# A change to a kernel

A Trainium2 kernel in raw Bass. Each change is traced through the code before it is run; then its result is given, and at the end why.

## The inputs

The reference program's inputs, by name, type and shape:

~~~text
x: float32 [2, 64, 1024]
ctx_4096: float32 [2, 1024, 1024]
L0_xattn_x1_scale: float32 [1]
L0_xattn_x1_zp: float32 [1]
L0_xattn_x2_scale: float32 [1]
L0_xattn_x2_zp: float32 [1]
L0_attn_wq: float32 [1024, 1024]
L0_attn_bq: float32 [1024]
L0_attn_wk: float32 [1024, 256]
L0_attn_bk: float32 [256]
L0_attn_wv: float32 [1024, 256]
L0_attn_bv: float32 [256]
L0_ffn_A: float32 [64, 16, 1024]
L0_ffn_B: float32 [64, 1024, 16]
L0_ffn_Wr: float32 [64, 1024]
L1_xattn_affine_w: float32 [16]
L1_xattn_affine_b: float32 [1]
L1_attn_Wq: float32 [1024, 1024]
L1_attn_Wk: float32 [1024, 256]
L1_attn_Wv: float32 [1024, 256]
L1_attn_Wo: float32 [1024, 1024]
L1_ffn_route_w: float32 [8, 1024]
L1_ffn_A: float32 [8, 16, 1024]
L1_ffn_Bw: float32 [8, 1024, 16]
~~~

## The kernel

This version passes the check below. Parts that the changes do not touch are left out, as marked.

~~~python
from contextlib import ExitStack
import numpy as np
import concourse.bass as bass
from concourse import mybir
F32 = mybir.dt.float32
BF16 = mybir.dt.bfloat16
U32 = mybir.dt.uint32
ALU = mybir.AluOpType
ACT = mybir.ActivationFunctionType
AX = mybir.AxisListType
P = 128
NB = 2
S = 64
D = 1024
KT = D // P
HALF = 512
H, KV, DH = 32, 8, 32
DKV = KV * DH
NPTS = 1024
NN = 16
TILES = NB * NPTS // P
# ... lines 22 to 26 left out
SCALING0 = 2.0
QMAX = 255.0
QMID = 128.0
MAGIC = 12582912.0
# ... lines 31 to 37 stand in the diff
C_ALL = 289
def shape_constants():
    c = np.zeros((P, C_ALL), np.float32)
    c[:, C_ID:C_ID + P] = np.eye(P, dtype=np.float32)
    half = DH // 2
    inv = (1.0 / np.float32(10000.0) ** (np.arange(half, dtype=np.float32) / np.float32(half))).astype(np.float32)
    pos = (np.arange(P) % S).astype(np.float32)
    ang = (pos[:, None] * inv[None, :]).astype(np.float32)
    c[:, C_COS:C_COS + DH] = np.tile(np.cos(ang), (1, 2))
    c[:, C_SIN:C_SIN + DH] = np.concatenate([-np.sin(ang), np.sin(ang)], axis=1)
    c[:, C_MASK:C_MASK + S] = np.where(np.arange(S)[None, :] <= pos[:, None], 0.0, MASKED)
    c[:, C_IOTA:C_IOTA + HI] = np.arange(HI)
    c[:, C_PCOL] = np.arange(P)
    f = np.arange(P) % S
    for b in range(NB):
        for j in range(4):
            c[:, C_SELJ + 4 * b + j] = (np.arange(P) // S == b) & (f % 4 == j)
    c[:, C_SELK:C_SELK + NN] = (f // 4)[:, None] == np.arange(NN)[None, :]
    return c
def build(nc, A, out):
    with ExitStack() as ctx:
        sems = {}
        def sem(name):
            if name not in sems:
                sems[name] = ctx.enter_context(nc.semaphore(name))
            return sems[name]
        def sb(name, shape, dt=F32):
            return ctx.enter_context(nc.sbuf_tensor(name, shape, dt))
        ring = sb("ring", [P, 4 * 2048])
        arc = sb("arc", [P, 8192])
        ard = sb("ard", [P, 8192])
        are = sb("are", [P, 12288])
        x = sb("x", [P, D])
        xn = sb("xn", [P, D])
        xnT = sb("xnT", [P, D])
        bufX = sb("bufX", [P, 2048])
        bufY = sb("bufY", [P, 2048])
        bufZ = sb("bufZ", [P, 1280])
        vsb = sb("vsb", [P, NB, DKV])
        hioh = sb("hioh", [P, TILES * NN, HI], BF16)
        knn_d = sb("knn_d", [P, NPTS])
        knn_rows = sb("knn_rows", [P, 2 * NPTS])
        wrT = sb("wrT", [P, KT, EXPERTS])
# ... lines 81 to 87 stand in the diff
        sden = sb("sden", [P, H])
        v8 = sb("v8", [P, 4, 8])
        idx = sb("idx", [P, TILES, NN], U32)
        lohi = sb("lohi", [P, P], U32)
        lof = sb("lof", [P, P])
        loT = sb("loT", [P, P], BF16)
        rt = sb("rt", [P, 6 * EXPERTS])
        tbl = bufZ[:, 0:192].rearrange("p (t c) -> p t c", t=3)
        tpart = sb("tpart", [P, 3, 64], BF16)
        wsel = sb("wsel", [P, 24])
        veps = sb("veps", [P, 1])
        bperm = sb("bperm", [P, 2 * HALF])
        onesr = bufY[0:1, 1536:1536 + P]
        xout = bufX[:, 0:D]
        ident = cst[:, C_ID:C_ID + P]
        cosb = cst[:, C_COS:C_COS + DH]
        sinb = cst[:, C_SIN:C_SIN + DH]
        maskb = cst[:, C_MASK:C_MASK + S]
# ... lines 106 to 108 left out
        r1, r2, d1, d2, ss = (sc2[:, i:i + 1] for i in range(5))
        dist_ps = ctx.enter_context(nc.psum_tensor("dist_ps", [P, NPTS], F32))
        bank = [dist_ps[:, 0:HALF], dist_ps[:, HALF:NPTS]] + [
            ctx.enter_context(nc.psum_tensor(f"bank{i}", [P, HALF], F32))[:, :] for i in range(2, 8)]
        c2 = arc[:, :].bitcast(BF16).rearrange("p (b k n) -> p b k n", b=NB, k=KT)
        BT = arc[:, :].rearrange("p (c n) -> p c n", c=KT)
        Wo = arc[:, :].rearrange("p (k n) -> p k n", k=KT)
        AT = ard[:, :].rearrange("p (k n) -> p k n", k=KT)
        Wq1 = ard[:, :].rearrange("p (k n) -> p k n", k=KT)
        W0 = are[:, :].rearrange("p (k n) -> p k n", k=KT)
        Wkv1 = are[:, 8192:12288].rearrange("p (k n) -> p k n", k=KT)
# ... lines 120 to 126 left out
        c1T = xnT[:, :].bitcast(BF16).rearrange("p (k b m) -> p k b m", k=KT, b=NB)
        xnTk = xnT[:, :].rearrange("p (k m) -> p k m", k=KT)
# ... lines 129 to 133 left out
        gcopy = [bufZ[:, 256 + HALF * i:256 + HALF * (i + 1)] for i in range(2)]
        masked = [bufX[:, HALF * i:HALF * (i + 1)] for i in range(4)]
# ... lines 136 to 143 left out
        w1T = knn_rows[:, 0:KT * (EXP1 + P)].rearrange("p (k n) -> p k n", k=KT)
        def layer_weights(l):
            if l == 0:
                return (lambda k, h: W0[:, k, h * HALF:(h + 1) * HALF], lambda k: W0[:, k, D:D + DKV],
                        lambda k: W0[:, k, D + DKV:D + 2 * DKV])
            return (lambda k, h: Wq1[:, k, h * HALF:(h + 1) * HALF], lambda k: Wkv1[:, k, 0:DKV],
# ... lines 150 to 157 left out
        def _(sp):
# ... lines 159 to 188 left out
            for i in range(4):
                sp.wait_ge(sem("c2_ready"), 5 + i)
                load(slot[i].rearrange("p (c n) -> p c n", c=2),
                     A["L0_ffn_A"].rearrange("(c k) r d -> (k r) c d", c=KT)[:, 2 * i:2 * i + 2, :], f"ld_a{i}")
# ... lines 193 to 200 left out
            def low_row(b):
# ... lines 202 to 205 left out
                load(LOb[b][0:1, :], lo_scratch[b].rearrange("p n -> (p n)").unsqueeze(0), f"row_done{b}")
# ... lines 207 to 214 left out
            load(Wo, A["L1_attn_Wo"].rearrange("(k p) n -> p k n", p=P), "ld_wo")
# ... lines 216 to 219 left out
        def _(pe):
            mm, tp = nc.tensor.matmul, nc.tensor.transpose
            def dist(t):
                b, u, n4 = t // 8, (t // 4) % 2, t % 4
                if t == 0:
                    pe.wait_ge(sem("ld_knn"), 8 * 16)
                if t:
                    pe.wait_ge(sem("dist_free"), t)
                q = knn_L[:, b, :].rearrange("r (u i n) -> r u n i", u=2, n=4)[:, u, n4, :]
                for h in range(2):
                    m = mm(bank[h][:, :], q, knn_R[:, b, h * HALF:(h + 1) * HALF], start=True, stop=True)
                m.then_inc(sem("dist_ready"), 1)
            def transpose_x(n):
                for h in range(2):
                    pe.wait_ge(sem("xn_ready"), 2 * NORM_OF[n] + h + 1)
                    for k in range(4 * h, 4 * h + 4):
                        m = tp(bank[2 + h][:, (k % 4) * P:(k % 4 + 1) * P], xn[:, k * P:(k + 1) * P], ident)
                    m.then_inc(sem("xnT_filled"), 1)
            def prep(g, bk):
# ... lines 239 to 243 left out
                for q in range(4):
                    if g < 16:
                        k, c = 2 * j + q // 2, q % 2
                        src = slot[s][:, c * D + k * P:c * D + (k + 1) * P]
                    else:
                        o = (g % 2) * HALF + q * P
                        src = permuted[(g - 16) // 2][:, o:o + P]
                    m = tp(bank[bk][:, q * P:(q + 1) * P], src, ident)
                m.then_inc(sem("prep_filled"), 1)
            def preps(first, n, banks):
                for i in range(n):
                    if i >= len(banks):
                        pe.wait_ge(sem("prep_evac"), first + i - len(banks) + 1)
                    prep(first + i, banks[i % len(banks)])
            def qkv(l, at):
                wq, wk, wv = layer_weights(l)
                groups = [(bank[4], lambda k: wq(k, 0), 0, HALF, "q_filled", "ld_wq"),
                          (bank[5], lambda k: wq(k, 1), HALF, HALF, "q_filled", "ld_wq"),
                          (bank[6][:, 0:DKV], wk, D, DKV, "k_filled", "ld_wk"),
                          (bank[7][:, 0:DKV], wv, D + DKV, DKV, "qkv_done", "ld_wv")]
                for g, (o, w, k0, n, filled, loaded) in enumerate(groups):
                    if l == 0:
                        mm(o, onesr[:, :], bias[:, k0:k0 + n], start=True, stop=False)
                    pe.wait_ge(sem(loaded), 16 * (l + 1))
                    for k in range(KT):
                        if (g, k) in at:
                            dist(at[g, k])
                        m = mm(o, xnTk[:, k, :], w(k), start=(l == 1 and k == 0), stop=(k == KT - 1))
                    m.then_inc(sem(filled), 1)
# ... lines 273 to 278 stand in the diff
                    pe.wait_ge(sem("ld_wr"), 16)
                    for k in range(KT):
                        m = tp(bank[4][:, k * EXPERTS:(k + 1) * EXPERTS], wrraw[:, k * P:(k + 1) * P],
                               ident[0:EXPERTS, 0:EXPERTS])
                    m.then_inc(sem("wrT_filled"), 1)
                    dist(7)
                    preps(*prep_a)
                    pe.wait_ge(sem("prep_evac"), prep_a[0] + prep_a[1])
                pe.wait_ge(sem("rope_done"), 3 * (l + 1))
                for h in range(2):
                    for c in range(4):
                        m = tp(bank[2 + h][:, c * P:(c + 1) * P], bufX[:, (4 * h + c) * P:(4 * h + c + 1) * P], ident)
                    m.then_inc(sem("qT_filled"), 1)
                for a in range(2):
                    m = tp(bank[6][:, a * P:(a + 1) * P], bufX[:, D + a * P:D + (a + 1) * P], ident)
                m.then_inc(sem("kT_filled"), 1)
                pe.wait_ge(sem("qkT_ready"), 3 * (l + 1))
                def scores(r):
                    for a in range(2):
                        for j in range(4):
                            for b in range(NB):
                                m = mm(bank[2 + r][S * b:S * b + S, (4 * a + j) * S:(4 * a + j + 1) * S],
                                       qT[32 * r:32 * r + 32, 4 * a + j, S * b:S * b + S],
                                       kTt[32 * r:32 * r + 32, a, S * b:S * b + S], start=True, stop=True)
                    m.then_inc(sem("scores_filled"), 1)
                def probs_transposed(r):
                    pe.wait_ge(sem("probs_ready"), 4 * l + r + 1)
                    for c in range(4):
                        m = tp(bank[2 + r][:, c * P:(c + 1) * P], bufY[:, r * HALF + c * P:r * HALF + (c + 1) * P], ident)
                    m.then_inc(sem("PT_filled"), 1)
                for r in range(3):
                    scores(r)
                if l == 0:
                    scores(3)
                    dist(8)
                    pe.wait_ge(sem("v_ready"), 4)
                    preps(*prep_b)
                    dist(9)
# ... lines 317 to 322 left out
                for r in range(4):
                    if r < 3:
                        probs_transposed(r + 1)
                    pe.wait_ge(sem("PT_ready"), 4 * l + r + 1)
                    for c in range(4):
                        g = 4 * (c // 2) + r
# ... lines 329 to 345 stand in the diff
                    for h in range(2):
                        m = mm(bank[4 + 2 * b + h][:, :], c1T[:, k, b, :], c2[:, b, k, h * HALF:(h + 1) * HALF],
                               start=(k == 0), stop=(k == KT - 1))
                if i % 4 == 3:
                    m.then_inc(sem("xattn0_filled"), 1)
            dist(2)
            transpose_x(1)
            pe.wait_ge(sem("xnT_ready"), 6)
# ... lines 354 to 360 stand in the diff
            pe.wait_ge(sem("xnT_ready"), 8)
            for k in range(KT):
                m = mm(bank[6][:, 0:EXPERTS], xnTk[:, k, :], wrT[:, k, :], start=(k == 0), stop=(k == KT - 1))
            m.then_inc(sem("route_filled"), 1)
            for h in range(2):
                for k in range(KT):
                    if k == 2:
                        dist(11 + h)
                    m = mm(bank[4 + h][:, :], xnTk[:, k, :], AT[:, k, h * HALF:(h + 1) * HALF],
                           start=(k == 0), stop=(k == KT - 1))
# ... lines 371 to 377 stand in the diff
                for c in range(4):
                    m = tp(bank[2 + h][:, c * P:(c + 1) * P], xn[:, (4 * h + c) * P:(4 * h + c + 1) * P], ident)
                m.then_inc(sem("hgT_filled"), 1)
# ... lines 381 to 388 stand in the diff
            pe.wait_ge(sem("lo_ready"), 2)
            tp(bank[0][:, P:2 * P], lof[:, :], ident).then_inc(sem("loT_filled"), 1)
            pe.wait_ge(sem("ld_f1"), 48)
            for h in range(2):
                for k in range(4):
                    m = tp(bank[2 + h][:, k * P:(k + 1) * P], a1raw[:, (4 * h + k) * P:(4 * h + k + 1) * P], ident)
                m.then_inc(sem("f1_filled"), 1)
            for h in range(2):
                pe.wait_ge(sem("perm_ready"), 9)
                for i in range(4):
                    m = tp(bank[4 + h][:, i * P:(i + 1) * P], permuted[8][:, (4 * h + i) * P:(4 * h + i + 1) * P], ident)
# ... lines 400 to 402 left out
            for hi in range(HI):
                m = mm(bank[6][:, 8 * hi:8 * hi + 8], xn[:, hi * LO:(hi + 1) * LO], wsel[:, 16:24], start=True, stop=True)
            m.then_inc(sem("table_filled"), 1)
            for k in range(KT):
                m = tp(bank[7][:, k * EXP1:(k + 1) * EXP1], rwraw[:, k * P:(k + 1) * P], ident[0:EXP1, 0:EXP1])
# ... lines 408 to 410 left out
            for g in range(TILES):
# ... lines 412 to 414 left out
                if g >= 4:
                    pe.wait_ge(sem("gather_copied") if g % 2 else sem("gather_masked"), g // 2 - 1)
                for kk in range(NN):
                    blk = (g % 8) * NN + kk
                    for part in range(3):
# ... lines 420 to 446 stand in the diff
            for k in range(KT):
                m = mm(bank[6][:, 0:EXP1 + P], xnTk[:, k, :], w1T[:, k, :], start=(k == 0), stop=(k == KT - 1))
            m.then_inc(sem("h1_filled"), 1)
            pe.wait_ge(sem("wh_ready"), 1)
            tp(bank[7][:, 0:P], xn[:, 0:P], ident).then_inc(sem("whT_filled"), 1)
            pe.wait_ge(sem("whT_ready"), 1)
            for h in range(2):
                mm(bank[4 + h][:, :], xnTk[:, 0, :], BT1[:, h * HALF:(h + 1) * HALF], start=True, stop=True)\
                    .then_inc(sem("ffn1_filled"), 1)
        @block.scalar
        def _(act):
            cp = nc.scalar.copy
# ... lines 459 to 462 left out
            def permute(u):
# ... lines 464 to 469 left out
                cp(permuted[u].rearrange("p (i k r) -> p i k r", i=8, k=8), src).then_inc(sem("perm_ready"), 1)
            def evac_preps(first, n, banks):
                for i in range(n):
                    g, bk = first + i, banks[i % len(banks)]
                    act.wait_ge(sem("prep_filled"), g + 1)
                    s, j = (g // 4) % 4, g % 4
                    if g < 16:
                        dst = AT[:, 2 * j:2 * j + 2, 256 * s:256 * s + 256]
                        src = bank[bk][:, :].rearrange("p (k n) -> p k n", k=2)
                    else:
                        dst = BT[:, 2 * s + j // 2, (j % 2) * HALF:(j % 2 + 1) * HALF]
                        src = bank[bk][:, :]
                    cp(dst, src).then_inc(sem("prep_evac"), 1)
            def attention(l, prep_a, prep_b):
                if prep_a:
                    act.wait_ge(sem("wrT_filled"), 1)
                    cp(wrT[:, :, :].rearrange("p k e -> p (k e)"), bank[4][:, :]).then_inc(sem("wrT_ready"), 1)
                    evac_preps(*prep_a)
                act.wait_ge(sem("qkv_done"), l + 1)
                for b in range(NB):
                    for dup in range(2):
                        cp(vsb[S * dup:S * dup + S, b, :], bank[7][S * b:S * b + S, 0:DKV]).then_inc(sem("v_ready"), 1)
                for h in range(2):
                    act.wait_ge(sem("qT_filled"), 2 * l + h + 1)
                    cp(bufZ[:, h * HALF:(h + 1) * HALF], bank[2 + h][:, :]).then_inc(sem("qkT_ready"), 1)
                act.wait_ge(sem("kT_filled"), l + 1)
                cp(bufZ[:, D:D + 2 * P], bank[6][:, 0:2 * P]).then_inc(sem("qkT_ready"), 1)
                def exponentials(r):
                    act.wait_ge(sem("scores_shifted"), 4 * l + r + 1)
                    p = bufY[:, r * HALF:(r + 1) * HALF]
                    nc.scalar.activation(p, p, ACT.Exp, scale=ATTN_SCALE).then_inc(sem("probs_ready"), 1)
                def evac_probs(r):
                    act.wait_ge(sem("PT_filled"), 4 * l + r + 1)
                    cp(bufX[:, r * HALF:(r + 1) * HALF], bank[2 + r][:, :]).then_inc(sem("PT_ready"), 1)
                exponentials(0)
                exponentials(1)
                if l == 0:
                    exponentials(2)
                    exponentials(3)
                    evac_preps(*prep_b)
                    for r in range(4):
                        evac_probs(r)
                else:
                    for r in range(2):
                        evac_probs(r)
                        exponentials(2 + r)
                    evac_probs(2)
                    evac_probs(3)
# ... lines 518 to 520 left out
            for i, n in enumerate(("L0_xattn_x1_scale", "L0_xattn_x1_zp", "L0_xattn_x2_scale", "L0_xattn_x2_zp")):
# ... lines 522 to 525 left out
            for n, (o, w) in (("L0_attn_bq", (0, D)), ("L0_attn_bk", (D, DKV)), ("L0_attn_bv", (D + DKV, DKV))):
                load(bufY[0:1, o:o + w], A[n].unsqueeze(0), "ld_bias")
# ... lines 528 to 531 left out
            for h in range(2):
                act.wait_ge(sem("xnT_filled"), h + 1)
                for b in range(NB):
                    src = bank[2 + h][:, :].rearrange("p (k m) -> p k m", k=4)[:, :, S * b:S * b + S]
                    cp(c1T[:, 4 * h:4 * h + 4, b, S * b:S * b + S], src).then_inc(sem("xnT_ready"), 1)
            for i in range(2, 8):
                scale_ctx(i)
            for b in range(NB):
                act.wait_ge(sem("xattn0_filled"), b + 1)
                o, s = S * b, S * (1 - b)
                for h in range(2):
                    nc.scalar.activation(bufX[o:o + S, h * HALF:(h + 1) * HALF], bank[4 + 2 * b + h][s:s + S, :],
                                         ACT.Copy, scale=sc2[s:s + S, 2:3]).then_inc(sem("colsum_ready"), 1)
            act.wait_ge(sem("xattn0_filled"), 2)
            def evac_stage(n):
                for h in range(2):
                    act.wait_ge(sem("xnT_filled"), 2 * n + h + 1)
                    cp(xnT[:, h * HALF:(h + 1) * HALF], bank[2 + h][:, :]).then_inc(sem("xnT_ready"), 1)
            evac_stage(1)
# ... lines 551 to 557 stand in the diff
            act.wait_ge(sem("route_top"), 1)
            nc.scalar.activation(rt[:, 256:320], rt[:, 0:64], ACT.Exp, bias=rstd[:, 2:3]).then_inc(sem("route_exp"), 1)
            for u in range(4, 8):
                permute(u)
            evac_preps(24, 8, (2, 3))
            for h in range(2):
                act.wait_ge(sem("hgT_filled"), h + 1)
                cp(xnT[:, h * HALF:(h + 1) * HALF], bank[2 + h][:, :]).then_inc(sem("hgT_ready"), 1)
# ... lines 566 to 569 left out
            cp(loT[:, :], bank[0][:, P:2 * P]).then_inc(sem("loT_ready"), 1)
            act.wait_ge(sem("dist_ready"), TILES)
            for h in range(2):
                act.wait_ge(sem("f1_filled"), h + 1)
                cp(w1T[:, 4 * h:4 * h + 4, EXP1:EXP1 + P], bank[2 + h][:, :].rearrange("p (k n) -> p k n", k=4))\
                    .then_inc(sem("f1_evac"), 1)
            act.wait_ge(sem("tile_done"), TILES)
            for h in range(2):
                act.wait_ge(sem("f1_filled"), h + 3)
# ... lines 579 to 585 stand in the diff
                cp(gcopy[p % 2], bank[3 + 2 * (p % 2)][:, :]).then_inc(sem("gather_copied"), 1)
            evac_stage(3)
# ... lines 588 to 594 stand in the diff
        @block.vector
        def _(dve):
            v = nc.vector
            chain = [0]
            def link(ins):
                chain[0] += 1
                ins.then_inc(sem("dve_chain"), 1)
# ... lines 602 to 609 stand in the diff
                for h in range(2):
                    c = slice(h * HALF, (h + 1) * HALF)
                    ins = v.tensor_scalar(xn[:, c], x[:, c], mv[:, 0:1], rstd[:, 0:1], ALU.subtract, ALU.mult)
                    if n:
                        ins.then_inc(sem("xn_ready"), 1)
                return ins
# ... lines 616 to 635 left out
            def high_parts(b):
                ib = idx[:, 8 * b:8 * b + 8, :].rearrange("p t k -> p (t k)")
                link(v.tensor_scalar(lohi[:, :], ib, 7, None, ALU.logical_shift_right))
                link(v.tensor_tensor(hioh[:, P * b:P * b + P, :], lohi[:, :].unsqueeze(2).to_broadcast([P, P, HI]),
                                     iota8.unsqueeze(1).to_broadcast([P, P, HI]), ALU.is_equal))
            def onehot(q):
                b, c = q // 4, q % 4
                dve.wait_ge(sem("lo_bcast"), q + 1)
                a = LOb[b][:, 4096 * c:4096 * c + 4096]
                v.tensor_scalar(a, a, pcol, None, ALU.is_equal).then_inc(sem("onehot_ready"), 1)
            def round_ctx(i):
                dve.wait_ge(sem("ctx_scaled"), i + 1)
                v.tensor_scalar(slot[i % 4], slot[i % 4], QMAX, MAGIC, ALU.min, ALU.add).then_inc(sem("ctx_rounded"), 1)
            def rope(src, lo, g):
                hd, nr = DH // 2, src.shape[1] // (g * DH)
                ps = src.rearrange("p (r j d) -> p r j d", j=g, d=DH)
                flat, prod = bufX[:, lo:lo + nr * g * DH], bufZ[:, lo:lo + nr * g * DH]
                dst = flat.rearrange("p (j r d) -> p r j d", j=g, d=DH)
                a = prod.rearrange("p (j r d) -> p r j d", j=g, d=DH)
                def table(t, w):
                    return t.unsqueeze(1).unsqueeze(1).to_broadcast([P, nr, g, w])
                v.tensor_tensor(a, ps, table(cosb, DH), ALU.mult)
                v.tensor_tensor(dst[:, :, :, 0:hd], ps[:, :, :, hd:DH], table(sinb[:, 0:hd], hd), ALU.mult)
                link(v.tensor_tensor(dst[:, :, :, hd:DH], ps[:, :, :, 0:hd], table(sinb[:, hd:DH], hd), ALU.mult))
                v.tensor_tensor(flat, flat, prod, ALU.add).then_inc(sem("rope_done"), 1)
            def attention(l, mid, late):
                for h in range(2):
                    dve.wait_ge(sem("q_filled"), 2 * l + h + 1)
                    rope(bank[4 + h], h * HALF, 4)
                    for t in mid[h]:
                        neighbours(t)
                dve.wait_ge(sem("k_filled"), l + 1)
                rope(bank[6][:, 0:DKV], D, 1)
                for t in mid[2]:
                    neighbours(t)
                smv = smx[:, :].rearrange("p (a r j) -> p r a j", a=2, r=4)
                sdv = sden[:, :].rearrange("p (a r j) -> p r a j", a=2, r=4)
                for r in range(4):
                    dve.wait_ge(sem("scores_filled"), 4 * l + r + 1)
                    ps = bank[2 + r][:, :].rearrange("p (c m) -> p c m", c=8)
                    pd = bufY[:, r * HALF:(r + 1) * HALF].rearrange("p (c m) -> p c m", c=8)
                    mx = rt[:, 8 * r:8 * r + 8]
                    if l:
                        link(v.tensor_tensor(pd, ps, maskb.unsqueeze(1).to_broadcast([P, 8, S]), ALU.add))
                        ps = pd
                    link(v.tensor_reduce(mx, ps, AX.X, ALU.max))
                    v.tensor_tensor(pd, ps, mx.unsqueeze(2).to_broadcast([P, 8, S]), ALU.subtract)\
                        .then_inc(sem("scores_shifted"), 1)
                if late:
                    neighbours(late[0])
                    low_parts(0)
                    high_parts(0)
                for r in range(4):
                    dve.wait_ge(sem("probs_ready"), 4 * l + r + 1)
                    ins = v.tensor_reduce(sdv[:, r], bufY[:, r * HALF:(r + 1) * HALF].rearrange("p (a j m) -> p a j m", a=2, j=4),
                                          AX.X, ALU.add)
                link(ins)
# ... lines 693 to 708 stand in the diff
            link(v.tensor_scalar(pts[:, 2, :], left[:, 2, :], -0.5, None, ALU.mult))
            link(v.tensor_copy(ptp[:, 0], pts[:, :, :]))
            link(v.tensor_tensor(left[:, :, :], pts[:, :, :], ptp[:, 0], ALU.subtract))
            link(v.tensor_copy(ptp[:, 1], left[:, :, :]))
# ... lines 713 to 716 left out
            def quantiser():
                dve.wait_ge(sem("ld_scal"), 64)
                v.reciprocal(sc2[:, 0:1], s1).then_inc(sem("scal_ready"), 1)
                v.reciprocal(sc2[:, 1:2], s2).then_inc(sem("scal_ready"), 1)
                v.tensor_scalar(sc2[:, 2:3], z1, -1.0, QMID, ALU.mult, ALU.add).then_inc(sem("scal_ready"), 1)
                v.tensor_scalar(sc2[:, 3:4], z2, -1.0, QMID, ALU.mult, ALU.add).then_inc(sem("scal_ready"), 1)
                v.tensor_tensor(sc2[:, 4:5], s1, s2, ALU.mult).then_inc(sem("scal_ready"), 1)
                dve.wait_ge(sem("scal_ready"), 5)
            dve.wait_ge(sem("ld_x"), 16)
            statistics(0)
            link(statistics(1))
            link(normalise(0, quantiser))
            link(v.tensor_scalar(xn[:, :], xn[:, :], r1, z1, ALU.mult, ALU.add))
# ... lines 730 to 740 stand in the diff
            link(v.tensor_tensor(wsel[:, 0:16], cst[:, C_SELK:C_SELK + NN], scal[:, 4:20], ALU.mult))
# ... lines 742 to 750 stand in the diff
                for h in range(2):
                    dve.wait_ge(sem("colsum_ready"), 2 * b + h + 1)
                    ins = v.scalar_tensor_tensor(out=bufX[o:o + S, D + h * HALF:D + (h + 1) * HALF],
                                                 in0=bank[4 + 2 * b + h][o:o + S, :], scalar=sc2[o:o + S, 7:8],
                                                 in1=bufX[o:o + S, h * HALF:(h + 1) * HALF], op0=ALU.add, op1=ALU.add)
                    if b:
                        link(ins)
                        xs = x[:, h * HALF:(h + 1) * HALF]
                        link(v.scalar_tensor_tensor(out=xs, in0=bufX[:, D + h * HALF:D + (h + 1) * HALF], scalar=ss,
                                                    in1=xs, op0=ALU.mult, op1=ALU.add))
                        ins = statistics(h)
            link(ins)
# ... lines 763 to 773 stand in the diff
            link(v.tensor_copy(s, bank[6][:, 0:EXPERTS]))
            link(v.max(v8[:, 2, :], s))
            link(v.match_replace(s1_, v8[:, 2, :], s, LOWEST))
            v.tensor_scalar(rstd[:, 2:3], v8[:, 2, 0:1], -1.0, None, ALU.mult).then_inc(sem("route_top"), 1)
# ... lines 778 to 782 left out
            link(v.tensor_tensor(G, ex, sel, ALU.mult))
            link(v.tensor_reduce(sc2[:, 9:10], G, AX.X, ALU.add))
            link(v.reciprocal(sc2[:, 10:11], sc2[:, 9:10]))
            link(v.tensor_scalar(sc2[:, 11:12], sc2[:, 10:11], SCALING0, None, ALU.mult))
            for h in range(2):
# ... lines 788 to 790 left out
                v.tensor_tensor(xn[:, h * HALF:(h + 1) * HALF].rearrange("p (e r) -> p e r", r=RANK),
                                bank[4 + h][:, :].rearrange("p (e r) -> p e r", r=RANK),
                                G[:, 32 * h:32 * h + 32].unsqueeze(2).to_broadcast([P, 32, RANK]), ALU.mult)\
# ... lines 794 to 798 left out
            for h in range(2):
                dve.wait_ge(sem("ffn0_filled"), h + 1)
                xv = x[:, :].rearrange("p (q i) -> p i q", i=8)[:, 4 * h:4 * h + 4, :]
                ins = v.scalar_tensor_tensor(out=xv, in0=bank[6 + h][:, :].rearrange("p (i q) -> p i q", i=4),
                                             scalar=sc2[:, 11:12], in1=xv, op0=ALU.mult, op1=ALU.add)
                link(ins)
                ins = statistics(h, xv)
                if h == 0:
                    onehot(0)
# ... lines 808 to 813 stand in the diff
            link(v.tensor_copy(tpart[:, 0, :], tbl[:, 0, :]))
            link(v.tensor_tensor(tbl[:, 1, :], tbl[:, 0, :], tpart[:, 0, :], ALU.subtract))
# ... lines 816 to 843 stand in the diff
                xs = x[:, h * HALF:(h + 1) * HALF]
                ins = v.scalar_tensor_tensor(out=xs, in0=bank[h][:, :], scalar=scal[:, 20:21], in1=xs, op0=ALU.add, op1=ALU.add)
                link(ins)
# ... lines 847 to 853 stand in the diff
                link(v.tensor_tensor(xs, bank[4 + h][:, :], xs, ALU.add))
                ins = statistics(h)
            link(ins)
            normalise(5)
            dve.wait_ge(sem("h1_filled"), 1)
            lg = rt[:, 0:8]
            link(v.tensor_copy(lg, bank[6][:, 0:EXP1]))
            link(v.max(v8[:, 2, :], lg))
            link(v.max_index(idx[:, 0, 0:8], v8[:, 2, :], lg))
            link(v.tensor_copy(rt[:, 8:9], idx[:, 0, 0:1]))
            link(v.tensor_scalar(rt[:, 16:24], iota8, rt[:, 8:9], v8[:, 2, 0:1], ALU.is_equal, ALU.mult))
            dve.wait_ge(sem("xnT_ready"), 12)
            v.tensor_tensor(xn[:, 0:P].rearrange("p (e r) -> p e r", r=RANK),
                            bank[6][:, EXP1:EXP1 + P].rearrange("p (e r) -> p e r", r=RANK),
                            rt[:, 16:24].unsqueeze(2).to_broadcast([P, EXP1, RANK]), ALU.mult).then_inc(sem("wh_ready"), 1)
            xo = xout.rearrange("p (q i) -> p i q", i=8)
            for h in range(2):
                dve.wait_ge(sem("ffn1_filled"), h + 1)
                xv = x[:, :].rearrange("p (q i) -> p i q", i=8)[:, 4 * h:4 * h + 4, :]
                v.tensor_tensor(xo[:, 4 * h:4 * h + 4, :], bank[4 + h][:, :].rearrange("p (i q) -> p i q", i=4), xv, ALU.add)\
                    .then_inc(sem("out_ready"), 1)
        @block.gpsimd
        def _(pool):
# ... lines 877 to 882 left out
            def power(n):
                pool.wait_ge(sem("stats_ready"), n + 1)
                g.tensor_scalar(veps[:, :], mv[:, 1:2], EPS, None, ALU.add).then_inc(sem("veps_ready"), 1)
                pool.wait_ge(sem("veps_ready"), n + 1)
                g.tensor_tensor(rstd[:, 0:1], veps[:, :], rstd[:, 1:2], ALU.pow).then_inc(sem("rstd_ready"), 1)
            def broadcast_low(q):
                b, c = q // 4, q % 4
                pool.wait_ge(sem(f"row_done{b}"), 16)
                a = LOb[b][:, 4096 * c:4096 * c + 4096]
                g.partition_broadcast(a, a[0:1, :], P).then_inc(sem("lo_bcast"), 1)
            power(0)
            for i in range(8):
                pool.wait_ge(sem("ctx_rounded"), i + 1)
                b, kp = i // 4, i % 4
                g.tensor_scalar(c2[:, b, 2 * kp:2 * kp + 2, :].rearrange("p k n -> p (k n)"), slot[i % 4], 1.0,
                                -(MAGIC + QMID), ALU.mult, ALU.add).then_inc(sem("c2_ready"), 1)
            power(1)
            power(2)
# ... lines 901 to 907 stand in the diff
                    pool.wait_ge(sem("gather_done"), 2 * p - 2)
                g.tensor_tensor(masked[2 + p % 2].rearrange("p (k j h) -> p k j h", k=NN, j=4),
# ... lines 910 to 917 stand in the diff
        "L0_attn_wq", "L0_attn_bq", "L0_attn_wk", "L0_attn_bk", "L0_attn_wv", "L0_attn_bv",
        "L0_ffn_A", "L0_ffn_B", "L0_ffn_Wr", "L1_xattn_affine_w", "L1_xattn_affine_b",
        "L1_attn_Wq", "L1_attn_Wk", "L1_attn_Wv", "L1_attn_Wo", "L1_ffn_route_w", "L1_ffn_A", "L1_ffn_Bw"]
def kernel(**inputs):
# ... lines 922 to 929 left out
    out = nc.dram_tensor("out", (NB, S, D), F32, kind="ExternalOutput").ap()
# ... lines 931 to 933 left out
~~~

## The check

Each version is built for the chip and then run in the instruction-level simulator with its race detector on. The run must end, and the outputs must be finite and agree with the reference within bounds. A version can fail by a data race, a semaphore race, a deadlock, NaN or inf, wrong values, a read of memory that it has not written, or a refusal by the build. The simulator fills memory that was never written with NaN and refuses most reads of bytes that still belong to an earlier tile.

## Change 1, to the kernel above

~~~diff
--- before.py
+++ after.py
@@ -31,7 +31,7 @@
 EPS = 1e-5
 ATTN_SCALE = float(1.0 / np.sqrt(np.float32(DH)))
 LOWEST = -3.0e38
-ONEHOT_AT = {1: 2, 2: 3, 3: 4, 4: 5, 5: 6, 6: 7}
+ONEHOT_AT = {0: 3, 2: 4, 3: 5, 4: 6, 5: 7}
 MASKED = -1.0e30
 NORM_OF = (0, 1, 2, 4, 5)
 C_ID, C_COS, C_SIN, C_MASK, C_IOTA, C_PCOL, C_SELJ, C_SELK = 0, 128, 160, 192, 256, 264, 265, 273
@@ -81,7 +81,7 @@
         cst = sb("cst", [P, C_ALL])
         scal = sb("scal", [P, 24])
         sc2 = sb("sc2", [P, 16])
-        stats = sb("stats", [P, 2, 6])
+        stats = sb("stats", [P, 4, 6])
         mv = sb("mv", [P, 2])
         rstd = sb("rstd", [P, 3])
         smx = sb("smx", [P, H])
@@ -273,6 +273,12 @@
             def transpose_low(b):
                 pe.wait_ge(sem("lo_ready"), b + 1)
                 tp(bank[7][:, P:2 * P], lof[:, :], ident).then_inc(sem("loT_filled"), 1)
+            def transpose_heads(n):
+                pe.wait_ge(sem("heads_ready"), n + 1)
+                for i in range(4):
+                    c = 4 * (i // 2) + 2 * n + i % 2
+                    m = tp(bank[6 + n][:, i * P:(i + 1) * P], xn[:, c * P:(c + 1) * P], ident)
+                m.then_inc(sem("oT_filled"), 1)
             def attention(l, at, prep_a, prep_b):
                 qkv(l, at)
                 if prep_a:
@@ -329,17 +335,20 @@
                         o = (2 * g + c % 2) * DH
                         for dup in range(2):
                             for b in range(NB):
-                                m = mm(bank[6 + dup][S * b:S * b + S, o:o + DH],
+                                m = mm(bank[(2 if r // 2 else 6) + dup][S * b:S * b + S, o:o + DH],
                                        PT[S * dup:S * dup + S, r, c, S * b:S * b + S],
                                        vsb[S * dup:S * dup + S, b, g * DH:(g + 1) * DH], start=True, stop=True)
-                m.then_inc(sem("attn_filled"), 1)
+                    if r % 2:
+                        m.then_inc(sem("attn_filled"), 1)
+                    if l and r == 2:
+                        transpose_heads(0)
             pe.wait_ge(sem("ld_cst"), 16)
             dist(0)
             transpose_x(0)
             pe.wait_ge(sem("xnT_ready"), 4)
             for i in range(8):
                 b = i // 4
-                if i == 4:
+                if i == 2:
                     dist(1)
                 pe.wait_ge(sem("c2_ready"), i + 1)
                 for k in range(2 * (i % 4), 2 * (i % 4) + 2):
@@ -354,7 +363,7 @@
             pe.wait_ge(sem("ld_bias"), 48)
             attention(0, {(0, 1): 3, (0, 6): 4, (1, 1): 5, (2, 1): 6}, (0, 8, (2, 3)), (8, 8, (6, 7)))
             dist(10)
-            preps(16, 8, (2, 3, 4, 5))
+            preps(16, 8, (4, 5))
             pe.wait_ge(sem("prep_evac"), 24)
             transpose_x(2)
             transpose_low(0)
@@ -371,7 +380,6 @@
                 m.then_inc(sem("h0_filled"), 1)
             dist(13)
             preps(24, 8, (2, 3))
-            dist(14)
             pe.wait_ge(sem("prep_evac"), 32)
             pe.wait_ge(sem("hg_ready"), 2)
             for h in range(2):
@@ -381,8 +389,8 @@
             pe.wait_ge(sem("hgT_ready"), 2)
             for h in range(2):
                 for c in range(KT):
-                    if h == 0 and c == 3:
-                        dist(15)
+                    if h == 0 and c in (0, 7):
+                        dist(14 if c == 0 else 15)
                     m = mm(bank[6 + h][:, :], xnTk[:, c, :], BT[:, c, h * HALF:(h + 1) * HALF],
                            start=(c == 0), stop=(c == KT - 1))
                 m.then_inc(sem("ffn0_filled"), 1)
@@ -420,27 +428,24 @@
                         m = mm(bank[2 + g % 4][:, kk * 32:(kk + 1) * 32], LOb[b][:, blk * P:(blk + 1) * P],
                                tpart[:, part, 32 * b:32 * b + 32], start=(part == 0), stop=(part == 2))
                 m.then_inc(sem("gather_filled"), 1)
-            pe.wait_ge(sem("gather_done"), TILES)
             R = bufY[:, 0:D].rearrange("p (u j m) -> p u j m", u=2, j=4)
-            for j in range(4):
-                for u in range(2):
+            for u in range(2):
+                pe.wait_ge(sem("gather_done"), TILES if u else TILES - 3)
+                for j in range(4):
                     m = tp(bank[j // 2][:, (j % 2) * 256 + u * P:(j % 2) * 256 + (u + 1) * P], R[:, u, j, :], ident)
-                if j % 2:
-                    m.then_inc(sem("mixed_filled"), 1)
+                    if u and j % 2:
+                        m.then_inc(sem("mixed_filled"), 1)
             transpose_x(3)
             pe.wait_ge(sem("xnT_ready"), 10)
             attention(1, {}, None, None)
-            pe.wait_ge(sem("heads_ready"), 1)
-            for h in range(2):
-                for c in range(4):
-                    m = tp(bank[2 + h][:, c * P:(c + 1) * P], xn[:, (4 * h + c) * P:(4 * h + c + 1) * P], ident)
-                m.then_inc(sem("oT_filled"), 1)
+            transpose_heads(1)
             pe.wait_ge(sem("ld_wo"), 16)
-            pe.wait_ge(sem("oT_ready"), 2)
-            for h in range(2):
-                for c in range(KT):
+            for h in range(2):
+                for i, c in enumerate((0, 1, 4, 5, 2, 3, 6, 7)):
+                    if h == 0 and i % 4 == 0:
+                        pe.wait_ge(sem("oT_ready"), i // 4 + 1)
                     m = mm(bank[4 + h][:, :], xnTk[:, c, :], Wo[:, c, h * HALF:(h + 1) * HALF],
-                           start=(c == 0), stop=(c == KT - 1))
+                           start=(i == 0), stop=(i == KT - 1))
                 m.then_inc(sem("wo_filled"), 1)
             transpose_x(4)
             pe.wait_ge(sem("xnT_ready"), 12)
@@ -551,7 +556,7 @@
             attention(0, (0, 8, (2, 3)), (8, 8, (6, 7)))
             for u in range(4):
                 permute(u)
-            evac_preps(16, 8, (2, 3, 4, 5))
+            evac_preps(16, 8, (4, 5))
             evac_stage(2)
             act.wait_ge(sem("loT_filled"), 1)
             cp(loT[:, :], bank[7][:, P:2 * P]).then_inc(sem("loT_ready"), 1)
@@ -579,7 +584,7 @@
                 cp(BT1[:, h * HALF:(h + 1) * HALF], bank[4 + h][:, :]).then_inc(sem("f1_evac"), 1)
             act.wait_ge(sem("f1_filled"), 5)
             cp(w1T[:, :, 0:EXP1], bank[7][:, 0:KT * EXP1].rearrange("p (k n) -> p k n", k=KT)).then_inc(sem("f1_evac"), 1)
-            for p in range(TILES // 2):
+            for p in range(TILES // 2 - 1):
                 act.wait_ge(sem("gather_filled"), 2 * p + 2)
                 if p >= 2:
                     act.wait_ge(sem("pool_masked"), p - 1)
@@ -588,7 +593,8 @@
             attention(1, None, None)
             for h in range(2):
                 act.wait_ge(sem("oT_filled"), h + 1)
-                cp(xnT[:, h * HALF:(h + 1) * HALF], bank[2 + h][:, :]).then_inc(sem("oT_ready"), 1)
+                cp(xnT[:, :].rearrange("p (a n m) -> p n a m", a=2, n=2)[:, h],
+                   bank[6 + h][:, :].rearrange("p (a m) -> p a m", a=2)).then_inc(sem("oT_ready"), 1)
             evac_stage(4)
             act.wait_ge(sem("whT_filled"), 1)
             cp(xnTk[:, 0, :], bank[7][:, 0:P]).then_inc(sem("whT_ready"), 1)
@@ -602,8 +608,8 @@
                 dve.wait_ge(sem("dve_chain"), chain[0])
             def statistics(h, view=None):
                 return v.bn_stats(stats[:, h, :], x[:, h * HALF:(h + 1) * HALF] if view is None else view)
-            def normalise(n, meanwhile=None):
-                v.bn_aggr(mv[:, :], stats[:, :, :]).then_inc(sem("stats_ready"), 1)
+            def normalise(n, meanwhile=None, parts=2):
+                v.bn_aggr(mv[:, :], stats[:, 0:parts, :]).then_inc(sem("stats_ready"), 1)
                 if meanwhile:
                     meanwhile()
                 dve.wait_ge(sem("rstd_ready"), n + 1)
@@ -693,16 +699,25 @@
                 link(v.reciprocal(smx[:, :], sden[:, :]))
                 for t in late[1:]:
                     neighbours(t)
-                dve.wait_ge(sem("attn_filled"), l + 1)
-                rd = smx[:, :].rearrange("p (g u) -> p g u", u=2)
-                ov = xn[:, :].rearrange("p (g u d) -> p g u d", g=16, u=2)
-                for u in range(2):
-                    ins = v.tensor_tensor(ov[:, :, u, :], bank[6 + u][:, :].rearrange("p (g d) -> p g d", g=16),
-                                          rd[:, :, u].unsqueeze(2).to_broadcast([P, 16, DH]), ALU.mult)
-                return ins
-            def add_to_x(first, last=False):
-                ins = v.tensor_tensor(x[:, :], x[:, :], first, ALU.add)
-                link(ins)
+                for n in range(2):
+                    dve.wait_ge(sem("attn_filled"), 2 * l + n + 1)
+                    rd = smx[:, :].rearrange("p (a n g u) -> p n a g u", a=2, n=2, g=4)[:, n]
+                    ov = xn[:, :].rearrange("p (a n g u d) -> p n a g u d", a=2, n=2, g=4, u=2)[:, n]
+                    for u in range(2):
+                        b = bank[(2 if n else 6) + u].rearrange("p (a n g d) -> p n a g d", a=2, n=2, g=4)[:, n]
+                        for a in range(2):
+                            ins = v.tensor_tensor(ov[:, a, :, u, :], b[:, a], rd[:, a, :, u].unsqueeze(2).to_broadcast([P, 4, DH]),
+                                                  ALU.mult)
+                    if l:
+                        ins.then_inc(sem("heads_ready"), 1)
+                    else:
+                        link(ins)
+                        xs, xh = (t[:, :].rearrange("p (a n m) -> p n a m", a=2, n=2)[:, n] for t in (x, xn))
+                        link(v.tensor_tensor(xs, xs, xh, ALU.add))
+                        for a in range(2):
+                            ins = v.bn_stats(stats[:, 2 * n + a, :], xs[:, a])
+                if l == 0:
+                    link(ins)
             dve.wait_ge(sem("ld_xy"), 32)
             link(v.tensor_tensor(left[:, 0:2, :], pts[:, 0:2, :], pts[:, 0:2, :], ALU.mult))
             link(v.tensor_tensor(left[:, 2, :], left[:, 0, :], left[:, 1, :], ALU.add))
@@ -730,11 +745,17 @@
             link(v.tensor_scalar(xn[:, :], xn[:, :], 0.0, QMAX, ALU.max, ALU.min))
             v.tensor_scalar(xn[:, :], xn[:, :], MAGIC, MAGIC + QMID, ALU.add, ALU.subtract).then_inc(sem("xn_ready"), 2)
             dve.wait_ge(sem("xn_ready"), 2)
+            def sums():
+                link(v.tensor_reduce(sc2[:, 5:6], xn[:, :], AX.X, ALU.add))
+                link(v.scalar_tensor_tensor(out=sc2[:, 6:7], in0=d1, scalar=float(D), in1=sc2[:, 5:6], op0=ALU.mult, op1=ALU.add))
+                link(v.tensor_tensor(sc2[:, 7:8], sc2[:, 6:7], d2, ALU.mult))
             between = {2: (nearest, 0), 3: (next_nearest, 0), 4: (nearest, 1), 5: (next_nearest, 1)}
             for i in range(8):
                 if i in between:
                     step, t = between[i]
                     step(t)
+                if i == 6:
+                    sums()
                 round_ctx(i)
             dve.wait_ge(sem("ld_cst"), 16)
             dve.wait_ge(sem("ld_affine"), 32)
@@ -742,9 +763,6 @@
             link(v.tensor_reduce(sc2[:, 8:9], wsel[:, 0:16], AX.X, ALU.add))
             v.tensor_scalar(wsel[:, 16:24], cst[:, C_SELJ:C_SELJ + 8], sc2[:, 8:9], None, ALU.mult)\
                 .then_inc(sem("wsel_ready"), 1)
-            link(v.tensor_reduce(sc2[:, 5:6], xn[:, :], AX.X, ALU.add))
-            link(v.scalar_tensor_tensor(out=sc2[:, 6:7], in0=d1, scalar=float(D), in1=sc2[:, 5:6], op0=ALU.mult, op1=ALU.add))
-            link(v.tensor_tensor(sc2[:, 7:8], sc2[:, 6:7], d2, ALU.mult))
             for b in range(NB):
                 dve.wait_ge(sem("xattn0_filled"), b + 1)
                 o = S * b
@@ -763,11 +781,8 @@
             normalise(1)
             for t in (2, 3, 4):
                 neighbours(t)
-            link(attention(0, [[5], [6], [7]], [8, 9]))
-            add_to_x(xn[:, :])
-            statistics(0)
-            link(statistics(1))
-            normalise(2)
+            attention(0, [[5], [6], [7]], [8, 9])
+            normalise(2, parts=4)
             neighbours(10)
             s, s1_, s2_, sel, ex, G = (rt[:, 64 * i:64 * i + 64] for i in range(6))
             dve.wait_ge(sem("route_filled"), 1)
@@ -808,6 +823,8 @@
                     high_parts(1)
             link(ins)
             normalise(3)
+            onehot(1)
+            onehot(2)
             dve.wait_ge(sem("table_filled"), 1)
             link(v.tensor_copy(tbl[:, 0, :].rearrange("p (m h) -> p m h", m=8),
                                bank[6][:, 0:64].rearrange("p (h m) -> p m h", m=8)))
@@ -816,28 +833,29 @@
             link(v.tensor_copy(tpart[:, 1, :], tbl[:, 1, :]))
             link(v.tensor_tensor(tbl[:, 2, :], tbl[:, 1, :], tpart[:, 1, :], ALU.subtract))
             v.tensor_copy(tpart[:, 2, :], tbl[:, 2, :]).then_inc(sem("table_ready"), 1)
-            onehot(1)
             R = bufY[:, 0:D].rearrange("p (u j b m) -> p u b j m", u=2, j=4, b=NB)
             def fold(g):
                 b, u, n4 = g // 8, (g // 4) % 2, g % 4
                 v.tensor_reduce(R[:, u, b, :, n4 * NN:(n4 + 1) * NN].rearrange("p j k -> p k j"),
                                 masked[2 * (g % 2) + g // 2 % 2].rearrange("p (k j h) -> p k j h", k=NN, j=4),
                                 AX.X, ALU.add).then_inc(sem("gather_done"), 1)
-            for p in range(TILES // 2):
-                g = 2 * p
-                if p in ONEHOT_AT:
-                    onehot(ONEHOT_AT[p])
+            def mask(g, to):
                 dve.wait_ge(sem("gather_filled"), g + 1)
-                v.tensor_tensor(masked[p % 2].rearrange("p (k j h) -> p k j h", k=NN, j=4),
+                v.tensor_tensor(masked[to].rearrange("p (k j h) -> p k j h", k=NN, j=4),
                                 bank[2 + g % 4][:, :].rearrange("p (k j h) -> p k j h", k=NN, j=4),
                                 hioh[:, g * NN:(g + 1) * NN, :].unsqueeze(2).to_broadcast([P, NN, 4, HI]), ALU.mult)\
                     .then_inc(sem("gather_masked"), 1)
+            for p in range(TILES // 2):
+                if p in ONEHOT_AT:
+                    onehot(ONEHOT_AT[p])
+                mask(2 * p, p % 2)
                 if p:
                     dve.wait_ge(sem("pool_masked"), p)
-                    fold(g - 1)
+                    fold(2 * p - 1)
                 dve.wait_ge(sem("gather_masked"), p + 1)
-                fold(g)
-            dve.wait_ge(sem("pool_masked"), TILES // 2)
+                fold(2 * p)
+            mask(TILES - 1, 3)
+            dve.wait_ge(sem("gather_masked"), TILES // 2 + 1)
             fold(TILES - 1)
             for h in range(2):
                 dve.wait_ge(sem("mixed_filled"), h + 1)
@@ -847,7 +865,7 @@
                 ins = statistics(h)
             link(ins)
             normalise(4)
-            attention(1, [[], [], []], []).then_inc(sem("heads_ready"), 1)
+            attention(1, [[], [], []], [])
             for h in range(2):
                 dve.wait_ge(sem("wo_filled"), h + 1)
                 xs = x[:, h * HALF:(h + 1) * HALF]
@@ -901,7 +919,9 @@
             for q in range(4):
                 broadcast_low(q)
             power(3)
-            for p in range(TILES // 2):
+            broadcast_low(4)
+            broadcast_low(5)
+            for p in range(TILES // 2 - 1):
                 gr = 2 * p + 1
                 pool.wait_ge(sem("gather_copied"), p + 1)
                 if p >= 2:
@@ -910,8 +930,8 @@
                                 gcopy[p % 2].rearrange("p (k j h) -> p k j h", k=NN, j=4),
                                 hioh[:, gr * NN:(gr + 1) * NN, :].unsqueeze(2).to_broadcast([P, NN, 4, HI]), ALU.mult)\
                     .then_inc(sem("pool_masked"), 1)
-                if p < 4:
-                    broadcast_low(4 + p)
+                if p < 2:
+                    broadcast_low(6 + p)
             power(4)
             power(5)
 _INS = ["x", "ctx_4096", "L0_xattn_x1_scale", "L0_xattn_x1_zp", "L0_xattn_x2_scale", "L0_xattn_x2_zp",
~~~

### Trace

1. Hunks in order.
- `ONEHOT_AT` is re-mapped.
- `stats` goes from 2 to 4 groups.
- PE gains `transpose_heads` (banks 6 and 7, `heads_ready`, `oT_filled`).
- Attention output for r=2,3 moves to banks 2 and 3, and `attn_filled` increments twice per layer.
- `dist(1)` moves to i=2.
- `preps(16,8)` uses banks 4 and 5 on PE and ACT.
- `dist(14)` moves inside the ffn0 loop, and `dist(15)` from c=3 to c=7.
- The mixed transposes are split by u, with `gather_done` thresholds 13 and 16.
- The Wo product is reordered, with staged `oT_ready` waits.
- ACT copies 7 gather tiles and writes xnT in a strided form.
- `normalise` gains `parts`.
- The DVE attention tail is split by n.
- `sums` moves earlier.
- `onehot(1)` and `onehot(2)` come before the table. `mask` is factored out, and tile 15 is masked on DVE.
- Pool runs `broadcast_low(4)` and `(5)` early, and loops 7 times.

2. Space. `stats` grows by 48 bytes. The printed tensors are as follows.
- Arenas: 36864 words, 147456 B.
- x, xn, xnT: 12288 B. bufX, bufY, bufZ: 21504 B. vsb: 2048 B. hioh: 4096 B.
- knn_d and knn_rows: 12288 B. wrT: 2048 B. cst: 1156 B.
- Small ones (scal, sc2, stats, mv, rstd, smx, sden, v8): 660 B.
- idx: 1024 B. lohi, lof, loT: 1280 B. rt: 1536 B. tpart: 384 B. wsel and veps: 100 B. bperm: 4096 B.
- Sum: 211964 B against about 208 KiB. About 1 KB is left, less any rounding. Lines 106-108 are not printed, but the growth itself is tiny.

3. Head indexing. PE uses `g = 4*(c//2)+r` and column block `2g + c%2` = 8a + 2r + c%2. With n = r//2 this is 8a + 4n + (2(r%2)+c%2). The DVE view `(a n g d)` of 2·2·4·32 = 512 matches. `smx` as `(a n g u)` is 32, and xn as `(a n g u d)` is 1024. Both cover the same heads, so each half reads only what its two r trips wrote.

4. Do r=2,3 overwrite live data in banks 2 and 3? Those banks hold the transposed probabilities of r=0 and 1. Trip r=2 waits `PT_ready` ≥ 4l+3, and ACT's `evac_probs(0)` and `(1)` come before that increment. The row tiles (dup) still go to different banks. Each matmul has start=True and stop=True on its own columns, so cleared bits hurt nothing.

5. Signals. `attn_filled` rises at r=1 and r=3, and DVE waits 2l+1 and 2l+2, giving 1,2 and 3,4. The Trainium skill says matmuls complete in program order, so the last `m` covers both banks. DVE reads banks 6/7 for n=0 while PE writes 5, 2 and 3, which are disjoint banks. SP's left-out lines might wait on these names; they cannot be seen.

6. Does `transpose_heads(0)` block for ever at l=1, r=2? It waits `heads_ready` ≥ 1. DVE needs `probs_ready` 8 and `attn_filled` 3. The first comes from ACT `exponentials(3)`, placed after `evac_probs(1)`, and the second was raised at r=1. ACT's `evac_probs(2)` and `(3)` need only `PT_filled`. No cycle exists. Banks 6 and 7 are free because `heads_ready` follows all four n=0 multiplies.

7. Transposed columns: n=0 gives c = 0,1,4,5 and n=1 gives 2,3,6,7. ACT writes xnT `(a n m)`[:, h], columns 256h..256h+255 and 512+256h onward, the same blocks. Wo reads 0,1,4,5 after `oT_ready` 1 and the rest after 2. Does ACT's h=1 copy touch blocks 4 and 5? Its bytes are 256-511 and 768-1023, so no byte is shared. Banks 4 and 5 were evacuated before `PT_ready` 8. `transpose_x(4)` overwrites banks 2/3 after `heads_ready` 2.

8. Layer 0 tail. `link(ins)` precedes the add, the add is linked before `bn_stats`, and the final link precedes `bn_aggr` over four 256-wide groups. Other norms read `stats[:, 0:2]`, which `statistics(0/1)` rewrites. `preps(16,8,(4,5))` leaves banks 2/3 to DVE. From i=2 it waits `prep_evac` ≥ 17, and ACT evacuates with the same bank tuple. `transpose_x(2)` writes 2/3 only after `xn_ready` 5, which follows DVE's reads.

9. `dist(1)` at i=2 waits `dist_free` 1. DVE's steps for tile 0 sit at i=2 and i=3 and depend on `dist(0)` and context scaling, not on PE's i=2 matmuls. `nearest(1)` is at i=4, after that release. Banks 0/1 stay apart from the open groups in 4-7.

10. `dist(14)` now follows `hg_ready` 2. Would DVE call `neighbours(14)` before it raises `hg_ready`? The calls for tiles 11 to 15 are in unprinted lines, so this remains unproved. `dist(15)` at c=7 still precedes `ffn0_filled`, as it did at c=3.

11. Onehot order. DVE issues 0; 1,2; then 3 at p=0, and 4, 5, 6, 7 at p=2..5. Pair p needs chunk p: pair 1 has chunk 1, pair 4 has chunk 4 from p=2, and pair 7 has chunk 7 from p=5. Pool supplies 0-3, then 4 and 5, then 6 after its p=0 mask and 7 after p=1. `onehot(6)` at p=4 waits `lo_bcast` 7, which needs only `gather_copied` 1.
Does early `broadcast_low(4)` hit live data? It waits `row_done1`, and SP has already filled that row. The full waits of `low_row(1)` are unprinted.

12. Gather counts. ACT copies p=0..6. PE at g=15 waits `gather_copied` 6, within 7. Pool masks 7, and DVE waits `pool_masked` p up to 7. `mask(15,3)` reads bank 5 after `gather_filled` 16 and writes `masked[3]`. Its last reader `fold(11)` is earlier on the DVE queue than `mask(14)`, whose `gather_masked` 8 DVE has waited for, and Pool's last write there (p=5) is covered by `pool_masked` 6. The wait `gather_masked` ≥ 9 equals 8+1, and `fold(15)` reads `masked[2+7%2]` = 3.

13. Mixed transposes. Folds run 0,1,...,15. The u=0 tiles are 0-3 and 8-11, all complete at count 12, and the wait is 13. Later folds write bufY 512-1023 while PE reads 0-511. `mixed_filled` rises at u=1, j=1 and j=3, when banks 0 and 1 are each whole. Bank 0's earlier ACT read fed row 1, which precedes those gathers.

14. `sums` reads xn after `xn_ready` 2 and d1, d2 after `scal_ready` 5, with links between. Nothing rewrites xn before the attention stage.

15. Weighing. No fault shows in printed lines. The riskiest new access is the attention output into banks 2/3, closed by the `PT_ready` wait before trip r=2. The residual risk is the hidden place of `neighbours(14)` and unseen SP waits on the re-counted semaphore. The forecast is a pass.

Verdict before the run: it passes the check (chance of passing: 80 in 100).

### Result

The version passed the check.

## Why change 1 passed

A near version failed with a data race:

~~~text
PsumBankConflict: PSUM bank conflict (core 0): Activation READ(bank5) and the earlier PE WRITE(bank5) both use PSUM bank 5, partitions 0-31, and nothing orders them: the earlier instruction is PE instruction #309 and engine Activation is only synchronized with PE instructions through #298.
Prior Instruction I-493 :  PE Matmult out=[dt.float32@bank5_set+384:[[512, 64], [1, 32]]] in=[dt.float32@vsb_set+32960:[[512, 64], [1, 32]], dt.float32@bufX_set+132352:[[2048, 64], [1, 64]]] start_tensor_calc=True stop_tensor_calc=True tile_size=(64, 64) tile_position=(64, 0) 
[cut]
~~~

From that version to this one (the hunks that bear on the fault; 6 others are left out):

~~~diff
--- before.py
+++ after.py
@@ -336,5 +336,5 @@
                         for dup in range(2):
                             for b in range(NB):
-                                m = mm(bank[6 - 2 * (r // 2) + dup][S * b:S * b + S, o:o + DH],
+                                m = mm(bank[(2 if r // 2 else 6) + dup][S * b:S * b + S, o:o + DH],
                                        PT[S * dup:S * dup + S, r, c, S * b:S * b + S],
                                        vsb[S * dup:S * dup + S, b, g * DH:(g + 1) * DH], start=True, stop=True)
@@ -705,5 +705,5 @@
                     ov = xn[:, :].rearrange("p (a n g u d) -> p n a g u d", a=2, n=2, g=4, u=2)[:, n]
                     for u in range(2):
-                        b = bank[6 - 2 * n + u].rearrange("p (a n g d) -> p n a g d", a=2, n=2, g=4)[:, n]
+                        b = bank[(2 if n else 6) + u].rearrange("p (a n g d) -> p n a g d", a=2, n=2, g=4)[:, n]
                         for a in range(2):
                             ins = v.tensor_tensor(ov[:, a, :, u, :], b[:, a], rd[:, a, :, u].unsqueeze(2).to_broadcast([P, 4, DH]),
~~~

The easiest place to break is where the r = 2 and r = 3 attention outputs land. Banks 2 to 5 still carry the transposed probabilities: `evac_probs(r)` reads `bank[2 + r]`. PE runs `probs_transposed(r + 1)`, then waits `sem("PT_ready"), 4 * l + r + 1`. At r = 2 that is 4l+3, so banks 2, 3 and 4 have been read and bank 5 may not have been.

This version writes `bank[(2 if r // 2 else 6) + dup]`, that is banks 2 and 3, which the wait covers. The near version wrote `6 - 2 * (r // 2) + dup`, banks 4 and 5.

Its message fits exactly. Offset 384 gives g = 6, and bufX offset 132352 is 64·2048 + 1280, so r = 2, c = 2, dup = 1, b = 0, in bank 5. In layer 0, PE has issued 298 instructions by the end of `probs_transposed(3)`, taking the left-out lines to hold `probs_transposed(0)`. The write is the 11th after that, #309. The unnamed read is therefore very likely `evac_probs(3)`, ordered only by `PT_filled`.

The deciding rule is in the message: an Activation read and a PE write of one bank need an order. The Trainium skill's PSUM page states the same for a bank and quadrant, and there a collision is an error on the chip (not run here).

The trace in hindsight. The forecast was right. Step 4 decided it: the r = 2 wait for `PT_ready` ≥ 4l+3 frees banks 2 and 3. Step 15 named that access as the riskiest.

Step 14 is false in "Nothing rewrites xn before the attention stage": `normalise(1)` rewrites xn before `attention(0`. It is harmless, since the `link` calls in `sums` finish its read first. Step 7 calls 256-511 and 768-1023 bytes; they are float32 columns of xnT, and its conclusion stands.

The other counts hold when redone: 211964 B, `prep_evac` 17, `gather_copied` 6, `gather_masked` 9, and u = 0 tiles complete at 12 against a wait of 13.

Steps 5, 10 and 11 left doubts on unprinted lines: SP waits, the place of `neighbours(14)`, and the waits of `low_row(1)`. The pass settles them for the simulator.

To carry over. When a matmul output moves to other PSUM banks inside a pipelined loop, list which bank each evacuation still reads and check that the wait before the first write counts that evacuation, not just the one for the current trip's operand.
